# A change to a kernel

A Trainium2 kernel in Tile. Each change is traced through the code before it is run; then its result is given, and at the end why.

## The inputs

The reference program's inputs, by name, type and shape:

~~~text
x: float32 [4, 128, 96, 96]
L0_conv_in_proj_w: float32 [512, 32]
L0_conv_in_proj_b: float32 [512]
L0_conv_dw_w: float32 [256, 1, 5]
L0_conv_ssm_in_w: float32 [32, 256]
L0_conv_ssm_delta_w: float32 [32, 256]
L0_conv_ssm_delta_b: float32 [32]
L0_conv_ssm_b_w: float32 [32, 256]
L0_conv_ssm_b_b: float32 [32]
L0_conv_ssm_c_w: float32 [32, 256]
L0_conv_ssm_c_b: float32 [32]
L0_conv_ssm_d: float32 [32]
L0_conv_ssm_out_w: float32 [256, 32]
L0_conv_mix_w: float32 [256, 64]
L0_conv_mix_b: float32 [256]
L0_conv_out_proj_w: float32 [128, 256]
L0_conv_out_proj_b: float32 [128]
L0_conv_fuse_w: float32 [128, 512]
L0_conv_fuse_b: float32 [128]
~~~

## The kernel

This version passes the check below.

~~~python
from contextlib import ExitStack
import concourse.bass as bass
import concourse.tile as tile
from concourse import mybir
from concourse._compat import with_exitstack
from concourse.masks import make_identity
F32 = mybir.dt.float32
I32 = mybir.dt.int32
AF = mybir.ActivationFunctionType
ALU = mybir.AluOpType
P = 128
B, DIM, HH, WW = 4, 128, 96, 96
L = HH * WW
HID, MH, K = 256, 32, 5
GN_GROUPS, GN_EPS = 32, 1e-5
DMIN, DMAX = 0.999, 0.9999
MID, HALF = 0.99945, 0.00044998
PAD = K // 2
R = 4
LN = 16
NS = HH // LN
N = LN * WW // R
M = WW // R
LAG = 6
UB = 8
NP = NS * R
TURN = (1, 2, 3, 0)
@with_exitstack
def conv_preact_kernel(
    ctx: ExitStack,
    tc: tile.TileContext,
    xr: bass.AP,
    xs: bass.AP,
    small: bass.AP,
    fuse: bass.AP,
    main: bass.AP,
    out: bass.AP,
):
    nc = tc.nc
    wp = ctx.enter_context(tc.tile_pool(name="weights", bufs=1))
    big = ctx.enter_context(tc.tile_pool(name="big", bufs=1))
    sp = ctx.enter_context(tc.tile_pool(name="stats", bufs=2))
    ps = ctx.enter_context(tc.tile_pool(name="psum", bufs=1, space=bass.MemoryType.PSUM))
    dp = ctx.enter_context(tc.tile_pool(name="kept", bufs=1, space=bass.MemoryType.DRAM))
    acc = big.tile([P, R, HH, M], F32, name="acc")
    accf = acc.rearrange("p r h m -> p (r h m)")
    x_in = [big.tile([P, R, N + 1], F32, name=f"x_in{s}") for s in range(2)]
    phases = [
        (b, order, dirs)
        for b in range(B)
        for order, dirs in (("V", ((0, 2), (1, 3))), ("H", ((2, 0), (3, 1))))
    ]
    units = []
    for ph, (b, order, dirs) in enumerate(phases):
        for st in range(NS):
            for k, p in enumerate(TURN):
                for s in range(2):
                    units.append(
                        {
                            "b": b,
                            "order": order,
                            "lay": dirs[s][0],
                            "dir": dirs[s][1],
                            "st": st,
                            "step": ph * NS + st,
                            "p": p,
                            "s": s,
                            "end": k == R - 1,
                            "id": f"{ph}_{st}_{p}_{s}",
                        }
                    )
    NU = len(units)
    psum = ps.tile([P, 8, 512], F32, name="psum")
    SSM, TAPS, PROJ = 0, 0, (4, 5)
    FRONT = (7, 6, 2, 3)
    def bank(i):
        return psum[:, i, :]
    def mm(o, col, lhsT, rhs, start, stop):
        r = slice(32 * col, 32 * col + 32)
        nc.tensor.matmul(o[r, : rhs.shape[-1]], lhsT, rhs, start=start, stop=stop,
                         skip_group_check=True)
    gmeans = wp.tile([P, 2, P], F32, name="gmean")
    gmean = gmeans[:, 0, :]
    per = DIM // GN_GROUPS
    nc.gpsimd.memset(gmean, 1.0 / per)
    for base, step, mult in ((0, -per, 1), (per - 1, per, -1)):
        nc.gpsimd.affine_select(
            out=gmean,
            in_=gmean,
            compare_op=ALU.is_ge,
            fill=0.0,
            base=base,
            pattern=[[step, GN_GROUPS], [0, per]],
            channel_multiplier=mult,
        )
    for e in range(2):
        nc.gpsimd.tensor_copy(gmeans[:, 1, bass.ts(e, 64)], gmeans[:, 0, bass.ts(1 - e, 64)])
    gmask = wp.tile([P, 4], F32, name="gmask")
    nc.gpsimd.memset(gmask, 1.0)
    for base, step, mult in ((0, -MH, 1), (MH - 1, MH, -1)):
        nc.gpsimd.affine_select(
            out=gmask,
            in_=gmask,
            compare_op=ALU.is_ge,
            fill=0.0,
            base=base,
            pattern=[[step, 4]],
            channel_multiplier=mult,
        )
    SC = 384
    NSC = L // SC
    stats, free = {}, [FRONT[1]]
    def stats_of(b):
        if b not in stats:
            stats[b] = sp.tile([P, NSC, 6], F32, tag="bn", name=f"bn_{b}")
        return stats[b]
    def product(o, lhsT, rhs):
        for c in range(4):
            mm(o, c, lhsT[:, 32 * c : 32 * c + 32], rhs, True, True)
    def stats_first(b):
        mv = sp.tile([P, 2], F32, tag="mv", name=f"mv_{b}")
        nc.vector.bn_aggr(mv, stats[b].rearrange("p c s -> p (c s)"))
        yield
        pm = bank(free[0])
        product(pm[:, 0:1], gmean, mv[:, 0:1])
        mean = sp.tile([P, 1], F32, tag="mean", name=f"mean_{b}")
        nc.vector.tensor_copy(mean, pm[:, 0:1])
        dev = sp.tile([P, 1], F32, tag="dev", name=f"dev_{b}")
        nc.vector.tensor_sub(dev, mv[:, 0:1], mean)
        ex = sp.tile([P, 1], F32, tag="ex", name=f"ex_{b}")
        nc.vector.scalar_tensor_tensor(ex, dev, dev, mv[:, 1:2], ALU.mult, ALU.add)
        gm4 = sp.tile([P, 4], F32, tag="gm4", name=f"gm4_{b}")
        nc.vector.tensor_scalar_mul(gm4, gmask, mean)
        yield
        pv = bank(free[0])
        for e in range(2):
            product(pv[:, e : e + 1], gmeans[:, e, :], ex)
        var = sp.tile([P, 2], F32, tag="var", name=f"var_{b}")
        nc.vector.tensor_scalar_add(var, pv[:, 0:2], GN_EPS)
        inv = sp.tile([P, 2], F32, tag="inv", name=f"inv_{b}")
        std = sp.tile([P, 2], F32, tag="err", name="std")
        nc.scalar.activation(std, var, AF.Sqrt)
        nc.scalar.activation(first_table, std[:, 0:1], AF.Silu)
        nc.vector.reciprocal(inv, std)
        yield
        wns = sp.tile([P, 2, P], F32, tag="wn", name=f"wn_{b}")
        for e in range(2):
            nc.vector.tensor_scalar_mul(wns[:, e, :], w_in[:, e, :], inv[:, e : e + 1])
        wn = wns[:, 0, :]
        bn = sp.tile([P, 8], F32, tag="bnorm", name=f"bnorm_{b}")
        stats[b] = (wns, bn)
        yield
        pb = bank(free[0])
        product(pb[:, 0:4], wn, gm4)
        for g in range(4):
            for q in range(R):
                mm(pb[:, 4 + g : 5 + g], q, wn[0:32, 32 * g : 32 * g + 32], mean[0:32, :], True, True)
        nc.vector.tensor_sub(bn, b_in, pb[:, 0:8])
        nc.vector.tensor_scalar_mul(bn[:, 2:4], bn[:, 2:4], 0.5)
    def stats_finish(b):
        mv, mean, dev, ex, gm4, var, inv, err, wns, bn = (
            sp.tile([P] + shape, F32, tag=tag, name=f"{tag}_{b}")
            for tag, shape in (
                ("mv", [2]), ("mean", [1]), ("dev", [1]), ("ex", [1]), ("gm4", [4]), ("var", [2]),
                ("inv", [2]), ("err", [2]), ("wn", [2, P]), ("bnorm", [8]),
            )
        )
        wn, pm = wns[:, 0, :], bank(7)
        def newton():
            nc.gpsimd.tensor_mul(err, inv, inv)
            nc.gpsimd.tensor_mul(err, err, var)
            nc.gpsimd.tensor_scalar(err, err, -0.5, 1.5, ALU.mult, ALU.add)
            nc.gpsimd.tensor_mul(inv, inv, err)
        def gather():
            nc.vector.bn_aggr(mv, stats[b].rearrange("p c s -> p (c s)"))
        def means():
            product(pm[:, 0:1], gmean, mv[:, 0:1])
        def spreads():
            nc.vector.tensor_copy(mean, pm[:, 0:1])
            nc.gpsimd.tensor_sub(dev, mv[:, 0:1], mean)
            nc.gpsimd.tensor_mul(ex, dev, dev)
            nc.gpsimd.tensor_add(ex, ex, mv[:, 1:2])
            nc.gpsimd.tensor_scalar(gm4, gmask, mean, None, ALU.mult)
        def variances():
            for e in range(2):
                product(pm[:, e : e + 1], gmeans[:, e, :], ex)
        def guess():
            bits = inv.bitcast(I32)
            nc.vector.tensor_single_scalar(bits, var.bitcast(I32), 1, ALU.logical_shift_right)
            nc.vector.tensor_scalar(bits, bits, -1.0, float(0x5F3759DF), ALU.mult, ALU.add)
            newton()
        def scale_w():
            for e in range(2):
                nc.gpsimd.tensor_scalar(wns[:, e, :], w_in[:, e, :], inv[:, e : e + 1], None, ALU.mult)
        def biases():
            product(pm[:, 0:4], wn, gm4)
            for g in range(4):
                for q in range(R):
                    mm(pm[:, 4 + g : 5 + g], q, wn[0:32, 32 * g : 32 * g + 32], mean[0:32, :], True, True)
        def finish():
            nc.vector.tensor_sub(bn, b_in, pm[:, 0:8])
            nc.gpsimd.tensor_scalar(bn[:, 2:4], bn[:, 2:4], 0.5, None, ALU.mult)
            stats[b] = (wns, bn)
        return {
            (0, 0): gather,
            (1, 1): means,
            (1, 2): spreads,
            (2, 1): variances,
            (2, 2): lambda: nc.vector.tensor_scalar_add(var, pm[:, 0:2], GN_EPS),
            (3, 0): guess,
            (4, 0): newton,
            (5, 0): newton,
            (6, 0): scale_w,
            (7, 1): biases,
            (7, 2): finish,
        }
    def half(s):
        return slice(64 * s, 64 * s + 64)
    def fresh(step):
        return step * UB < NU and step % NS < NS // 2
    def load_front(step, s, r, q):
        if fresh(step):
            un = units[step * UB + s]
            nc.sync.dma_start(
                x_in[s][r, q, :], xs[un["b"], un["lay"], r, q, bass.ds(un["st"] * N, N + 1)]
            )
    def gate_at(un):
        return (un["p"] + PAD) % R, (un["p"] + PAD) // R
    def mirror(n):
        if n % NP < NP // 2:
            return None
        st, k = divmod(n % NP, R)
        return (NS - 1 - st) * R + TURN.index(R - 1 - TURN[k])
    def load_gate(i):
        if i < NU and mirror(i // 2) is None:
            un = units[i]
            q, _ = gate_at(un)
            nc.sync.dma_start(
                x_in[un["s"]][half(1 - un["s"]), q, :],
                xs[un["b"], un["lay"], half(1 - un["s"]), q, bass.ds(un["st"] * N, N + 1)],
            )
    def load(src, name, queue=nc.sync):
        t = wp.tile(list(src.shape), F32, tag=name, name=name)
        queue.dma_start(t, src)
        return t
    def load_x(chunks):
        for c, n in chunks:
            nc.sync.dma_start(accf[:, bass.ds(c * SC, n * SC)], xr[b0, :, bass.ds(c * SC, n * SC)])
            for e in range(c, c + n):
                nc.vector.bn_stats(stats_of(b0)[:, e, :], accf[:, bass.ts(e, SC)])
    rp = ctx.enter_context(tc.tile_pool(name="shared", bufs=1))
    def shared():
        return rp.tile([P, 16 * P], F32, tag="shared", name="shared")
    b0 = phases[0][0]
    mid = wp.tile([P, 1], F32, name="mid")
    nc.gpsimd.memset(mid, MID)
    first_table = wp.tile([P, 1], F32, name="first_table")
    nc.gpsimd.memset(first_table, 1.0)
    nc.scalar.activation(first_table, first_table, AF.Sqrt)
    w_small = load(small, "small", nc.scalar)
    load_x([(0, 1), (1, 1), (2, 1), (3, 2), (5, 2), (7, 3), (10, 4), (14, 4), (18, 4), (22, 2)])
    w_out_fuse = shared()
    nc.sync.dma_start(w_out_fuse[:, 0 : 2 * HID + 4 * P], fuse)
    w_main = load(main, "main")
    for s in range(2):
        load_front(0, s, half(s), slice(0, R))
    for i in range(UB):
        load_gate(i)
    w_dw = w_small[:, 0:64].rearrange("p (s g m) -> p s g m", s=2, g=4)
    b_in, w_tap, b_proj = w_small[:, 64:72], w_small[:, 72:77], w_small[:, 77:79]
    d_sb, b_mix, b_out, b_fuse = (w_small[:, a:b] for a, b in ((79, 80), (80, 82), (82, 83), (83, 84)))
    w_edge = w_small[:, 84:86]
    w_out = w_out_fuse[:, 0:HID]
    w_fuse = w_out_fuse[:, HID : HID + 4 * P].rearrange("p (d c) -> p d c", d=4)
    w_mix = w_out_fuse[:, HID + 4 * P : 2 * HID + 4 * P].rearrange("p (j c) -> p j c", j=2)
    w_of = w_out_fuse[:, 2 * HID + 4 * P :].rearrange("p (d j c) -> p d j c", d=4, j=2)
    w_in, w_proj = (
        w_main[:, bass.ts(e, HID)].rearrange("p (j c) -> p j c", j=2) for e in range(2)
    )
    w_so = w_main[:, bass.ts(2, HID)]
    def less_of(p):
        return 1 if p < 2 else 0
    def less_rows(s, p):
        low = 64 * ((less_of(p) + s + 1) % 2)
        return slice(low, low + 64)
    band = wp.tile([P, 2, R, 4, 32], F32, name="band")
    less = wp.tile([P, R, 4, 32], F32, name="less")
    w_fin = wp.tile([P, 4, 2, P], F32, name="w_fin")
    b_fin = wp.tile([P, 1], F32, name="b_fin")
    id32 = wp.tile([P, 32], F32, name="id32")
    ident = w_out_fuse[:, 2 * HID + 4 * P : 2 * HID + 5 * P]
    make_identity(nc, ident)
    for q in range(R):
        r = slice(32 * q, 32 * q + 32)
        nc.gpsimd.tensor_copy(id32[r, :], ident[r, r])
    for s in range(2):
        for p in range(R):
            for k in range(2):
                r, to = slice(0, P), band[:, s, p]
                if k == less_of(p):
                    r, to = less_rows(s, p), less[:, p]
                m = R * k - p + R - 1
                shape = [r.stop - r.start, 4, 32]
                nc.gpsimd.tensor_mul(
                    to[r],
                    id32[r].unsqueeze(1).broadcast_to(shape),
                    w_dw[r, s, :, m : m + 1].broadcast_to(shape),
                )
    nc.gpsimd.tensor_scalar_mul(b_proj[64:P, 0:1], b_proj[64:P, 0:1], 0.5)
    nc.gpsimd.tensor_scalar_mul(
        w_proj[:, :, 2 * MH : 3 * MH], w_proj[:, :, 2 * MH : 3 * MH], 0.5
    )
    wk = ctx.enter_context(tc.tile_pool(name="work", bufs=2))
    gates = [wk.tile([P, 2, 2, N], F32, tag=f"gate{e}", bufs=1, name=f"gate{e}") for e in range(2)]
    kept = [
        [dp.tile([P, 2, 2, N], F32, tag=f"kept{e}_{m}", name=f"kept{e}_{m}") for m in range(NP // 2)]
        for e in range(2)
    ]
    chunks = {}
    chunk_plan = {}
    for ph in range(0, 2 * B - 2, 2):
        singles = [ph * NP + t for t in range(NP) if t % R > 1]
        places = singles * 2
        if ph == 0:
            places = singles[2:] * 2 + [LAG - 1, NP - 4, NP - 3, NP - 2]
        for c, t in enumerate(sorted(places)):
            chunk_plan.setdefault(t, []).append((ph // 2 + 1, c))
    def chunks_of(t):
        return chunk_plan.get(t, [])
    def load_chunks(t):
        ahead = chunks_of(t - 1) + chunks_of(t) + chunks_of(t + 1)
        for b, c in ahead:
            if (b, c) not in loaded and len(chunks) < 3:
                loaded.add((b, c))
                chunks[b, c] = wk.tile([P, SC], F32, tag="xs", bufs=3, name=f"xs_{b}_{c}")
                nc.sync.dma_start(chunks[b, c], xr[b, :, bass.ts(c, SC)])
    loaded = set()
    def stats_chunks(t):
        for b, c in chunks_of(t):
            if (b, c) not in chunks:
                load_chunks(t)
            nc.vector.bn_stats(stats_of(b)[:, c, :], chunks.pop((b, c)))
    sils = {}
    kept_sil = [
        [dp.tile([P, 2, 2, N + 1], F32, tag=f"sil{e}_{g}", name=f"sil{e}_{g}") for g in range(R)]
        for e in range(2)
    ]
    def front(i, banks):
        for _ in front_parts(i, banks):
            pass
    def front_parts(i, banks, half=False):
        step, g = divmod(i, R)
        if step * UB >= NU:
            return
        st = step % NS
        if st in (NS // 2, NS // 2 + 1):
            sils[step] = sils[step - 1 - 2 * (st - NS // 2)]
        elif st == NS - 1 and g < 3:
            load_silu(step, (g + 1,))
        elif g == 0 and fresh(step):
            sils[step] = wk.tile([P, 2, 2, 4, N + 1], F32, tag="sil", name=f"sil_{step}")
        if fresh(step):
            yield from compute_front(step, g, banks, half)
        if st == 0:
            for j in range(2):
                edges(step, g, j, nc.gpsimd)
        after_front(step, g)
    def edges(step, g, j, engine):
        sil = sils[step]
        if j == 0:
            for s in range(2):
                engine.memset(sil[64 * s : 64 * s + 64, s, 0, g, 0:1], 0.0)
        elif g < 2:
            engine.memset(sil[:, :, 1, g, 0:1], 0.0)
    def after_front(step, g):
        if step % NS == NS - 2:
            for s in range(2):
                load_front(step + 2, s, half(s), slice(g, g + 1))
        elif step % NS < NS - 2:
            if g == R - 1:
                for s in range(2):
                    load_front(step + 1, s, slice(64 * s, 64 * s + 32), slice(0, R))
            for s in range(2):
                load_front(step + 1, s, slice(64 * s + 32, 64 * s + 64), slice(g, g + 1))
        if g == R - 1 and fresh(step):
            keep_lone(step)
        if step and step % NS == 0:
            keep_silu(step, g)
    def keep_silu(step, g):
        nc.sync.dma_start(kept_sil[step // NS % 2][g], sils[step][:, :, :, g, :])
    def load_silu(step, gs):
        if 0 in gs:
            sils[step] = wk.tile([P, 2, 2, 4, N + 1], F32, tag="sil", name=f"sil_{step}")
        for g in gs:
            nc.sync.dma_start(sils[step][:, :, :, g, :], kept_sil[step // NS % 2][g])
    def in_proj(step, g, s, j, bk):
        for c in range(4):
            in_proj_tile(step, g, s, j, bk, c)
    def in_proj_tile(step, g, s, j, bk, c):
        wn = stats[units[step * UB]["b"]][0]
        r = slice(64 * s + 32 * j, 64 * s + 32 * j + 32)
        m, q = (c, g) if j else (g, R - 1 - c if s else c)
        mm(bank(bk), c, wn[r, s, 32 * m : 32 * m + 32], x_in[s][r, q, :], True, True)
    def silu(step, g, s, j, bk):
        bn = stats[units[step * UB]["b"]][1]
        nc.scalar.activation(
            sils[step][:, s, j, g, :],
            bank(bk)[:, : N + 1],
            AF.Silu,
            bias=bn[:, 1:2] if j else bn[:, 4 + g : 5 + g],
        )
    def silu_both(step, g, j, b0):
        bn = stats[units[step * UB]["b"]][1]
        nc.scalar.activation(
            sils[step][:, :, j, g, :],
            psum[:, b0 : b0 + 2, : N + 1],
            AF.Silu,
            bias=bn[:, 1:2] if j else bn[:, 4 + g : 5 + g],
        )
    def compute_front(step, g, banks, half=False):
        parts = [(s, j) for s in range(2) for j in range(2)]
        for s, j in parts:
            in_proj(step, g, s, j, banks[2 * s + j])
        yield
        for s, j in parts:
            silu(step, g, s, j, banks[2 * s + j])
            if half and (s, j) == (0, 1):
                yield
    def gate(bi, s, j, to):
        un = units[bi]
        q, off = gate_at(un)
        r = slice(64 * (1 - s) + 32 * j, 64 * (1 - s) + 32 * j + 32)
        nc.tensor.matmul(bank(to)[:, :N], stats[un["b"]][0][r, s, :], x_in[s][r, q, off : off + N],
                         start=True, stop=True)
    def gate_tile(n, s, j, to, c):
        un = units[2 * n + s]
        q, off = gate_at(un)
        r = slice(64 * (1 - s) + 32 * j, 64 * (1 - s) + 32 * j + 32)
        mm(bank(to), c, stats[un["b"]][0][r, s, bass.ts(c, 32)], x_in[s][r, q, off : off + N],
           True, True)
    turning = (6, 0, 2)
    def ssm(bi, s):
        k = bi - NU + 8 + s
        return turning[k % 3] if bi >= NU - 8 else SSM + 2 * s
    def out_of(bi, s, j):
        z = tbs[bi]
        r = slice(64 * j + 32 * s, 64 * j + 32 * s + 32)
        nc.tensor.matmul(bank(ssm(bi, s) + j)[:, :N], w_so[r, bass.ts(j, P)], z[r, :],
                         start=(bi, s) not in seeded, stop=True, skip_group_check=True)
    def out_tile(bi, s, j, c):
        r = slice(64 * j + 32 * s, 64 * j + 32 * s + 32)
        mm(bank(ssm(bi, s) + j), c, w_so[r, bass.ds(j * P + 32 * c, 32)], tbs[bi][r, :], False, True)
    seeded = set()
    def under(bi, s):
        seeded.add((bi, s))
        nc.scalar.copy(psum[:, ssm(bi, s) : ssm(bi, s) + 2, :N], us[bi][:, s])
    def tanh_one(n, to, s, j, bk):
        bn = stats[units[2 * n]["b"]][1]
        nc.scalar.activation(
            to[:, s, j, :], bank(bk)[:, :N], AF.Tanh, bias=bn[:, 2 + j : 3 + j], scale=0.5
        )
    def tanh_into(n, to, j, source):
        bn = stats[units[2 * n]["b"]][1]
        nc.scalar.activation(to, source, AF.Tanh, bias=bn[:, 2 + j : 3 + j], scale=0.5)
    def keep(n):
        return kept[n // NP % 2][n % NP]
    old_gates = {}
    def tile_of(n):
        return gates[n % 2]
    def load_kept(n):
        m = mirror(n)
        if n % NP < 3 and 1 < n < NU // 2:
            nc.sync.dma_start(tile_of(n), kept[n // NP % 2][n % NP])
        if n < NU // 2 - R and m is not None:
            nc.sync.dma_start(tile_of(n), kept[n // NP % 2][m])
    def load_last(t):
        n = NU // 2 - R
        if t == n:
            lasts.append(wk.tile([P, 2, 2, 4, N + 1], F32, tag="sil", name="last_gates"))
        for e in ((0, 1), (), (2,), (3,))[t - n]:
            old_gates[n + e] = lasts[0][:, :, :, e, :N]
            nc.sync.dma_start(old_gates[n + e], kept[n // NP % 2][mirror(n + e)])
    lasts = []
    def gating(bi, s):
        v = units[bi + s]["v"] = us[bi][:, s]
        m = mirror(bi // 2)
        if m is None:
            g = tile_of(bi // 2)[:, s]
        else:
            g = old_gates.get(bi // 2, tile_of(bi // 2))[:, 1 - s, :, ::-1]
        pz = psum[:, ssm(bi, s) : ssm(bi, s) + 2, :N]
        if (bi, s) not in seeded:
            nc.vector.tensor_add(pz, pz, v)
        nc.vector.scalar_tensor_tensor(v, g, 1.0, pz, ALU.add, ALU.mult)
    us = {}
    def columns(step, sil, k):
        if fresh(step):
            return sil[..., k : k + N]
        return sil[..., 1 - k : 1 - k + N][..., ::-1]
    def blocks(step):
        return [sils[step][:, s if fresh(step) else 1 - s, 0] for s in range(2)]
    def conv(i, banks, alone=False):
        step, p = units[i]["step"], units[i]["p"]
        sil, k, b0 = blocks(step), less_of(p), min(banks)
        for s in range(2):
            for g in range(4):
                mm(bank(b0 + s), g, band[:, s, p, g, :], columns(step, sil[s][:, g, :], 1 - k),
                   True, alone)
    def alone(p):
        return p in (0, R - 1)
    edge_sil = [
        [dp.tile([4, 4, 32, N + 1], F32, tag=f"edge{e}_{st}", name=f"edge{e}_{st}") for st in range(NS // 2)]
        for e in range(2)
    ]
    lone = {}
    def edge_of(step):
        st = step % NS
        return edge_sil[step // NS % 2][st if fresh(step) else NS - 1 - st]
    def keep_lone(step):
        for e, r in enumerate((slice(96, P), slice(0, 32))):
            for s in range(2):
                nc.sync.dma_start(
                    edge_of(step)[2 * e + s].rearrange("g c n -> c g n"), sils[step][r, s, 0, :, :]
                )
    def load_lone(step):
        lone[step] = wk.tile([P, 4, N + 1], F32, tag="lone", bufs=1, name=f"lone_{step}")
        nc.sync.dma_start(lone[step], edge_of(step).rearrange("a g c n -> (g c) a n"))
    def add_lone(i, banks):
        step, p = units[i]["step"], units[i]["p"]
        k = less_of(p)
        if fresh(step):
            slots = lone[step][:, 0::3] if p else lone[step][:, 2:0:-1]
        else:
            slots = lone[step][:, 1:3] if p else lone[step][:, 3::-3]
        nc.vector.scalar_tensor_tensor(
            us[i][:, :, 0, :],
            columns(step, slots, k),
            w_edge[:, 1 - k : 2 - k],
            psum[:, banks[0] : banks[0] + 2, :N],
            ALU.mult,
            ALU.add,
        )
    def conv_less(i, banks, copy=True):
        step, p = units[i]["step"], units[i]["p"]
        sil, k, b0 = blocks(step), less_of(p), min(banks)
        for g in range(4):
            for s in range(2):
                r = less_rows(s, p)
                mm(bank(b0 + s), g, less[r, p, g, :], columns(step, sil[s][r, g, :], k),
                   False, True)
        if copy:
            copy_u(i, banks)
    def copy_u(i, banks):
        b0 = min(banks)
        if banks == PROJ:
            for s in range(2):
                nc.scalar.copy(us[i][:, s, 0, :], bank(b0 + s)[:, :N])
        else:
            nc.scalar.copy(us[i][:, :, 0, :], psum[:, b0 : b0 + 2, :N])
    def less_both(i, banks):
        step, p = units[i]["step"], units[i]["p"]
        sil, k = blocks(step), less_of(p)
        for g in range(4):
            for s in range(2):
                r = less_rows(s, p)
                mm(bank(banks[s]), g, less[r, p, g, :], columns(step, sil[s][r, g, :], k), False, True)
    def new_u(i):
        us[i] = wk.tile([P, 2, 2, N], F32, tag="u", bufs=LAG + 2, name=f"u_{units[i]['id']}")
    def taps(i, ks, first=None):
        un = units[i]
        step = un["step"]
        sil = sils[step][:, :, 1] if fresh(step) else sils[step][:, ::-1, 1, ::-1]
        part = psum[:, TAPS : TAPS + 2, :N]
        for k in ks:
            off, q = divmod(un["p"] + k, R)
            src = columns(step, sil[:, :, q, :], off)
            if k == 0 and first:
                first.tensor_scalar_mul(part, src, w_tap[:, 0:1])
            elif k == 0:
                nc.scalar.activation(part, src, AF.Copy, scale=w_tap[:, 0:1])
            else:
                nc.vector.scalar_tensor_tensor(
                    us[i][:, :, 1, :] if k == K - 1 else part,
                    src,
                    w_tap[:, k : k + 1],
                    part,
                    ALU.mult,
                    ALU.add,
                )
    scans, tbs, tms = {}, {}, {}
    qb, qc, qa, qs = (slice(MH * i, MH * (i + 1)) for i in range(4))
    def proj(i, banks, apart=False, between=None):
        step, p = units[i]["step"], units[i]["p"]
        if step not in scans:
            t0 = wk.tile([P, N, R], F32, tag="t0", name=f"t0_{step}")
            scans[step] = t0.rearrange("p n r -> p r n")
        ta = scans[step]
        tb = tbs[i] = wk.tile([P, N], F32, tag="t1", bufs=LAG + 1, name=f"t1_{units[i]['id']}")
        turns = [(e, j) for j in ((1, 0) if i else (0, 1)) for e in range(2)]
        apart = apart or not i
        for e, j in sorted(turns) if apart and i else turns:
            if i == 0 and (e, j) == (0, 0):
                first = front_parts(R, (5, 4, 2, 3), half=True)
                next(first)
                next(first)
                first_tap(2)
                for _ in first:
                    pass
            for c, cols in enumerate(((qb, qb, qa, qa), (qs, qs, qc, qc))[e]):
                first, end = (j == 0, j == 1) if apart else (j == 1, j == 0)
                mm(bank(banks[e]), c, w_proj[:, j, cols], us[i][:, c % 2, j, :], first, end)
        pa, pb = (bank(bk)[:, :N] for bk in banks)
        tm = tms[i] = wk.tile([P, N], F32, tag="tm", bufs=1, name=f"tm_{units[i]['id']}")
        nc.scalar.activation(tm, pa, AF.Tanh, bias=b_proj[:, 0:1])
        if between:
            between()
        nc.scalar.copy(tb[0:64, :], pb[0:64, :])
        by_scalar = i == NU - 2 or i > 2 * NP and i // 2 % NP == 7
        if by_scalar:
            nc.scalar.activation(
                ta[64:P, p, :], tm[64:P, :], AF.Identity, bias=mid[64:P, :], scale=HALF
            )
        nc.scalar.activation(tb[64:P, :], pb[64:P, :], AF.Tanh, bias=b_proj[64:P, 1:2])
        if not by_scalar:
            nc.gpsimd.tensor_scalar(*decay(i))
        nc.gpsimd.tensor_mul(ta[0:64, p, :], tb[0:64, :], tm[0:64, :])
    def decay(i):
        a = scans[units[i]["step"]][64:P, units[i]["p"], :]
        return (a, tms[i][64:P, :], HALF, MID, ALU.mult, ALU.add)
    def scale_s(i):
        s = tbs[i][0:64, :]
        nc.scalar.activation(s, s, AF.Copy, scale=d_sb[0:64, 0:1])
    def first_tap(i):
        if i < NU:
            taps(i, range(1))
    def scan(step, part):
        ta = scans[step]
        seq = ta.rearrange("p r n -> p (n r)")
        r = bass.ts(part, R * N // 2)
        if part:
            init = ta[64:P, R - 1, N // 2 - 1 : N // 2]
        elif units[step * UB]["st"] == 0:
            init = 0.0
        else:
            init = scans[step - 1][64:P, R - 1, N - 1 : N]
        nc.vector.tensor_tensor_scan(
            seq[64:P, r], seq[64:P, r], seq[0:64, r], init, ALU.mult, ALU.add
        )
    def outputs(i, copy=nc.gpsimd.tensor_copy, engine=nc.gpsimd, r=slice(0, N)):
        ta, tb, p = scans[units[i]["step"]], tbs[i], units[i]["p"]
        engine.tensor_mul(ta[0:64, p, r], tb[64:P, r], ta[64:P, p, r])
        engine.tensor_add(tb[0:64, r], ta[0:64, p, r], tb[0:64, r])
        if copy:
            copy(tb[64:P, :], tb[0:64, :])
    done, reload = [], []
    def planes(t, at):
        r, lines = at
        return t.rearrange("p (r h m) -> p r h m", r=R, m=M)[:, r, lines, :]
    def send():
        for b, at in done:
            nc.sync.dma_start(planes(out[b], at), planes(accf, at))
            if b + 1 < B:
                reload.append((b + 1, at))
        done.clear()
    def with_bias(bu):
        return bu["order"] == "H" and bu["st"] >= NS // 2
    def accumulate(bu, bk, adder=nc.gpsimd, last=False):
        b, s, p, st = bu["b"], bu["s"], bu["p"], bu["st"]
        py = bank(bk)
        direct, biased = last and (s == 1 or bu["order"] == "H"), with_bias(bu)
        for j in range(2):
            for c in range(4):
                mm(py, c, w_fin[:, bu["dir"], j, 32 * c : 32 * c + 32], bu["v"][:, j, :],
                   j == 0, j == 1)
        y = py[:, :N]
        if not direct:
            ys = wk.tile([P, N], F32, tag="ys", bufs=4, name=f"ys_{bu['id']}")
            if biased:
                nc.scalar.activation(ys, y, AF.Identity, bias=b_fin)
            else:
                nc.scalar.copy(ys, y)
            y = ys
        if s == 1:
            y, p, st = y[:, ::-1], R - 1 - p, NS - 1 - st
        if bu["order"] == "V":
            part = acc.rearrange("p r (m q) c -> p m q r c", q=R)[
                :, :, p, :, bass.ds(st * LN // R, LN // R)
            ]
            y = y.rearrange("p (c r m) -> p m r c", r=R, m=M)
        else:
            part = acc[:, p, bass.ts(st, LN), :]
            y = y.rearrange("p (h m) -> p h m", m=M)
        def add():
            if direct and biased:
                adder.scalar_tensor_tensor(part, y, b_fin, part, ALU.add, ALU.add)
            else:
                adder.tensor_add(part, y, part)
            k = TURN.index(bu["p"])
            if bu["order"] == "H" and bu["st"] >= NS // 2:
                lines = bass.ts(st, LN)
                if b + 1 == B and bu["st"] == NS - 1 and k > 1:
                    done.append((b, (slice(p, p + 1), lines)))
                elif k == 1:
                    done.append((b, (slice(1, 3), lines)))
                elif k == 3:
                    done.append((b, (slice(0, R, 3), lines)))
        return add
    later = {}
    def piece(t, place):
        later.pop((t % NP, place), lambda: None)()
    waiting, held = [], []
    def recurrence(t):
        i, k = 2 * t, t % R
        if k < 2 and 0 <= t // R - 1 < NU // UB:
            scan(t // R - 1, k)
        if 0 <= i - 10 < NU:
            outputs(i - 10)
    def head_banks(t):
        return PROJ if t % 2 or t >= LAG else FRONT[1::-1]
    early = [None]
    def pair(t):
        i = 2 * t
        banks = head_banks(t)
        if t == R:
            load_lone(1)
        if t:
            new_u(i)
            taps(i, range(1, K))
            single = alone(units[i]["p"])
            conv(i, banks, single)
            if single:
                add_lone(i, banks)
            else:
                conv_less(i, banks, False)
                for s in range(2):
                    nc.vector.tensor_copy(us[i][:, s, 0, :], bank(min(banks) + s)[:, :N])
            first_tap(i + 2)
            front(t + R, FRONT if banks == PROJ else (5, 4, 2, 3))
        recurrence(t)
        stats_chunks(t)
        load_chunks(t + 2)
        proj(i, banks)
        n, s = divmod(t, 2)
        if s == 0:
            early[0] = tile_of(n) if n < 2 else shared()[:, : 4 * N].rearrange(
                "p (s j n) -> p s j n", s=2, j=2
            )
        for j in range(2):
            gate(2 * n, s, j, 2 + j)
        for j in range(2):
            tanh_one(n, early[0], s, j, 2 + j)
        load_gate(2 * n + s + UB)
        for g in {0: (0, 1), 1: (2, 3)}.get(t, ()):
            keep_silu(0, g)
        if s:
            nc.sync.dma_start(kept[0][n], early[0])
        if t > 0:
            s = tbs[i - 2][0:64, :]
            nc.gpsimd.tensor_scalar(s, s, d_sb[0:64, 0:1], None, ALU.mult)
    def pair_on(t):
        i, k, n, end = 2 * t, t % R, t - LAG, NU // 2
        bi, last = 2 * n, t == end - 1
        late = n > 1 and (n - 1) % (NP * 2) == 0
        un = units[i]
        single = alone(un["p"])
        step, g = divmod(t + R, R)
        fronted, gated = fresh(step), None
        if mirror(n + 1) is None and (n + 1) % NP > 2:
            gated = n + 1
            to = tile_of(gated)
        elif t % NP in (17, 18, 19) and t + LAG + 1 < end:
            gated = t + LAG + 1
            shift = t % NP - 17
            if shift == 0:
                early[0] = shared()[:, : 5 * N].rearrange("p (e n) -> p e n", n=N)
            to = early[0]
        banks, w = (PROJ, FRONT[:2]) if fronted else ((6, 7), PROJ)
        adder = (nc.vector, True) if last else ()
        front(t + R, FRONT)
        if k == 0 and un["st"] == NS // 2:
            lone[un["step"]] = lone[un["step"] - 1]
        elif k == 0:
            load_lone(un["step"])
        if not fronted:
            under(bi, 1)
        if k in (1, 3) or late:
            for b, at in reload:
                nc.sync.dma_start(planes(accf, at), planes(xr[b], at))
            reload.clear()
        if t < end - 2:
            send()
        new_u(i)
        taps(i, range(1, K))
        conv(i, banks, single)
        if single:
            add_lone(i, banks)
        recurrence(t)
        piece(t, 0)
        stats_chunks(t)
        if t + 2 < end:
            load_chunks(t + 2)
        if fronted:
            under(bi, 1)
            under(bi, 0)
        for add in held:
            add()
        held.clear()
        def add_next(bk):
            if n:
                add = accumulate(waiting.pop(0), bk, *adder)
                held.append(add) if late or k == R - 1 and not last else add()
        add_next(w[0])
        if not fronted:
            if not single:
                conv_less(i, banks, False)
            under(bi, 0)
            if not single:
                copy_u(i, banks)
        add_next(w[1])
        if fronted:
            if not single:
                conv_less(i, banks)
            if t % NP == 20:
                scale_s(i - 4)
            scale_s(i - 2)
        def gate_of(s, j, bk):
            if gated is not None:
                gate(2 * gated, s, j, bk)
        gate_of(1, 1, 4)
        out_of(bi, 0, 0)
        out_of(bi, 0, 1)
        out_of(bi, 1, 1)
        gate_of(1, 0, 7)
        gate_of(0, 0, 6)
        out_of(bi, 1, 0)
        gate_of(0, 1, 5)
        piece(t, 1)
        for s in range(2):
            gating(bi, s)
            if s == 0 and gated is not None:
                for x, y in ((1, 4), (0, 5)):
                    if gated % NP > 2:
                        tanh_one(gated, to, x, 1, y)
                    else:
                        spot = to[:, (1 - x - shift) % 5]
                        tanh_into(gated, spot, 1, bank(y)[:, :N])
                        nc.sync.dma_start(keep(gated)[:, x, 1], spot)
        piece(t, 2)
        first_tap(i + 2)
        if gated is not None:
            if gated % NP > 2:
                both = to[:, :, 0]
            else:
                spot = 2 - shift
                both = to[:, spot : spot + 2]
            tanh_into(gated, both, 0, psum[:, 6:8, :N])
        if un["order"] == "V" and un["b"] + 1 < B and un["st"] == NS - 1 and k == R - 1:
            later.update(stats_finish(un["b"] + 1))
        if gated is not None:
            for s in range(2):
                load_gate(2 * gated + s + UB)
        if t % NP in (14, 15, 16, 17):
            for s in range(2):
                load_gate(2 * (t + 10) + s)
        if gated is not None:
            if gated % NP > 2:
                nc.sync.dma_start(keep(gated), to)
            else:
                nc.sync.dma_start(keep(gated)[:, :, 0], both)
        load_kept(n + 2)
        if last:
            for s in range(2):
                under(bi + 2, s)
            outputs(i - 8, None)
        proj(i, PROJ, not fronted)
        if not late:
            for add in held:
                add()
            held.clear()
        if not fronted and (t % NP != 19 or t + R >= end):
            scale_s(i - 2)
        waiting.extend(units[bi : bi + 2])
        if t >= end - 4:
            load_last(t)
        if not fronted and step % NS == NS - 2 and g == R - 1:
            load_silu(step + 1, (0,))
        if n % (NP * 2) == 0:
            send()
    def tail():
        first, end = NU // 2 - LAG, NU // 2
        wait = []
        def ssm_out(n):
            for s in range(2):
                for j in range(2):
                    out_of(2 * n, s, j)
        def z_copy(n):
            nc.scalar.copy(tbs[2 * n][64:P, :], tbs[2 * n][0:64, :])
        def gate_units(n):
            for s in range(2):
                gating(2 * n, s)
                under(2 * n + 2, s)
        def product(n, s, bk):
            if s == 0:
                accumulate(units[2 * n], bk)()
            else:
                wait.append(accumulate(units[2 * n + 1], bk, nc.vector, True))
        def add():
            wait.pop(0)()
            send()
        z_copy(first + 1)
        ssm_out(first)
        gate_units(first)
        adds = [accumulate(waiting.pop(0), bk) for bk in (4, 5)]
        scale_s(NU - 2)
        for part in range(2):
            scan(NU // UB - 1, part)
            outputs(2 * first + 4, None, r=bass.ts(part, N // 2))
        ssm_out(first + 1)
        outputs(2 * first + 8, None)
        for held_add in adds:
            held_add()
        gate_units(first + 1)
        outputs(2 * first + 6, None, nc.vector)
        outputs(2 * first + 10, None)
        product(first, 0, 4)
        product(first, 1, 5)
        z_copy(first + 2)
        product(first + 1, 0, 4)
        add()
        ssm_out(first + 2)
        for n in range(first + 2, end - 1):
            gate_units(n)
            z_copy(n + 1)
            product(n - 1, 1, 5)
            add()
            product(n, 0, 4)
            ssm_out(n + 1)
        send()
        last = 2 * (end - 1)
        half = N // 2
        for s in range(2):
            bu = units[last + s]
            v = us[last][:, s]
            g = old_gates[last // 2][:, 1 - s, :, ::-1]
            for e in range(2):
                r = bass.ts(e, half)
                pz = psum[:, ssm(last, s) : ssm(last, s) + 2, r]
                nc.vector.scalar_tensor_tensor(v[:, :, r], g[:, :, r], 1.0, pz, ALU.add, ALU.mult)
        spots = iter((5, 4, 2, 3, 7, 6))
        for i, s, e in ((-2, 1, 0), (-1, 0, 0), (-1, 0, 1), (-2, 1, 1), (-1, 1, 0), (-1, 1, 1)):
            i += NU // 2
            bu = units[2 * i + s]
            r = bass.ts(e, half)
            py = bank(next(spots))
            for j in range(2):
                for c in range(4):
                    mm(py, c, w_fin[:, bu["dir"], j, 32 * c : 32 * c + 32], us[2 * i][:, s, j, r],
                       j == 0, j == 1)
            y = py[:, :half]
            lines = bu["st"] * LN + e * LN // 2
            if s:
                lines = HH - lines - LN // 2
                y = y[:, ::-1]
            r = R - 1 - bu["p"] if s else bu["p"]
            part = acc[:, r, bass.ds(lines, LN // 2), :]
            y = y.rearrange("p (h m) -> p h m", m=M)
            if not with_bias(bu):
                nc.vector.tensor_add(part, y, part)
            else:
                nc.vector.scalar_tensor_tensor(part, y, b_fin, part, ALU.add, ALU.add)
            if s and bu["end"]:
                at = slice(r, r + 1), bass.ds(lines, LN // 2)
            elif e:
                at = slice(r, r + 1), bass.ts(NS - 1 - bu["st"] if s else bu["st"], LN)
            else:
                continue
            nc.sync.dma_start(planes(out[bu["b"]], at), planes(accf, at))
    def start():
        def filler(n):
            nc.tensor.matmul(
                bank(7)[:, :n], accf[:, bass.ds(10 * SC, P)], accf[:, bass.ds(10 * SC, n)],
                start=True, stop=True,
            )
        def outer(d, i, copy):
            for j in range(2):
                nc.tensor.matmul(
                    bank(i)[:, bass.ts(j, P)], w_out[:, bass.ts(j, P)], w_fuse[:, d, :],
                    start=True, stop=True,
                )
            copy(w_of[:, d].rearrange("p j c -> p (j c)"), bank(i)[:, : 2 * P])
        def inner(ds, i):
            for n, (d, j) in enumerate((d, j) for d in ds for j in range(2)):
                nc.tensor.matmul(
                    bank(i)[:, bass.ts(n, P)], w_mix[:, j, :], w_of[:, d, j, :],
                    start=n == 0, stop=True, skip_group_check=True,
                )
            to = w_fin[:, ds[0] : ds[-1] + 1].rearrange("p d j c -> p (d j c)")
            nc.vector.tensor_scalar_mul(to, bank(i), 0.5)
        pieces = stats_first(b0)
        for n in (512, 512, 512):
            filler(n)
        next(pieces)
        for n in (512, 512):
            filler(n)
        next(pieces)
        outer(0, 0, nc.scalar.copy)
        outer(1, 1, nc.scalar.copy)
        next(pieces)
        outer(2, 4, nc.scalar.copy)
        next(pieces)
        outer(3, 5, nc.vector.tensor_copy)
        filler(128)
        for _ in pieces:
            pass
        sils[0] = wk.tile([P, 2, 2, 4, N + 1], F32, tag="sil", name="sil_0")
        banks = ((2, 3), (6, 7), (0, 1), (4, 5)), ((2, 3), (6, 7), (4, 5), (2, 3))
        def burst(j, g):
            for s in range(2):
                in_proj(0, g, s, j, banks[j][TURN.index(g) if j else g][s])
        def silus(j, g):
            for s in range(2):
                silu(0, g, s, j, banks[j][TURN.index(g) if j else g][s])
            edges(0, g, j, nc.vector)
        def load_rows(j, r):
            for s in range(2):
                load_front(1, s, slice(64 * s + 32 * j, 64 * s + 32 * j + 32), r)
        for g in range(R):
            burst(0, g)
        silus(0, 0)
        burst(1, TURN[0])
        silus(0, 1)
        burst(1, TURN[1])
        silus(0, 2)
        inner((0, 1), 0)
        inner((2, 3), 1)
        for w in (w_of, w_fuse):
            for e in (2, 1):
                nc.gpsimd.tensor_add(w[:, 0:e], w[:, 0:e], w[:, e : 2 * e])
        load_rows(0, slice(0, R))
        load_rows(1, slice(TURN[0], TURN[0] + 1))
        silus(0, 3)
        new_u(0)
        burst(1, TURN[2])
        silus(1, TURN[0])
        taps(0, (0,), nc.vector)
        burst(1, TURN[3])
        load_rows(1, slice(TURN[1], R))
        load_rows(1, slice(0, TURN[0]))
        silus(1, TURN[1])
        taps(0, (1,))
        conv(0, head_banks(0))
        silus(1, TURN[2])
        taps(0, (2,))
        silus(1, TURN[3])
        conv_less(0, head_banks(0))
        taps(0, (3, 4))
        keep_lone(0)
        load_lone(0)
        pf = bank(3)
        terms = [(w_of[:, 0, j, :], b_mix[:, j : j + 1]) for j in range(2)] + [(w_fuse[:, 0, :], b_out)]
        for i, (lhsT, rhs) in enumerate(terms):
            nc.tensor.matmul(pf[:, 0:1], lhsT, rhs, start=(i == 0), stop=(i == len(terms) - 1))
        nc.scalar.activation(b_fin, pf[:, 0:1], AF.Identity, bias=b_fuse)
    with tc.manual_schedule(
        engines={
            nc.tensor.engine, nc.vector.engine, nc.scalar.engine, nc.gpsimd.engine, nc.sync.engine
        }
    ):
        start()
        for t in range(LAG):
            pair(t)
        for t in range(LAG, NU // 2):
            pair_on(t)
        tail()
_NAMES = ["xr", "xs", "small", "fuse", "main"]
def kernel(**inputs):
    import numpy as np
    import concourse.bacc as bacc
    from concourse.bass_utils import run_bass_kernel_spmd
    v = {k.removeprefix("L0_conv_"): np.asarray(a) for k, a in inputs.items()}
    x = v["x"]
    def halves(wT):
        return wT.reshape(2, P, -1).transpose(1, 0, 2)
    seq_h = x.reshape(B, DIM, L)
    seq_v = x.transpose(0, 1, 3, 2).reshape(B, DIM, L)
    seqs = np.stack([seq_v, seq_v[:, :, ::-1], seq_h, seq_h[:, :, ::-1]], axis=1)
    seqs[:, 1::2] = np.roll(seqs[:, 1::2], 64, axis=2)
    seqs = np.pad(seqs, ((0, 0), (0, 0), (0, 0), (PAD, PAD)))
    dw = np.pad(v["dw_w"].reshape(HID, K)[:P].reshape(4, 32, K), ((0, 0), (0, 0), (R - 1, R)))
    bb, cb, db = v["ssm_b_b"], v["ssm_c_b"], v["ssm_delta_b"]
    mix = np.zeros((P, 2, P), np.float32)
    for g in range(4):
        r = slice((g % 2) * 64, (g % 2) * 64 + 64)
        mix[r, g // 2, r] = v["mix_w"][g * 64 : (g + 1) * 64, :]
    w_in = v["in_proj_w"].reshape(4, P, 32).transpose(0, 2, 1).reshape(P, P)
    small = [
        np.stack([dw[..., q : q + 8] for q in range(R)])
        .transpose(0, 2, 1, 3)[[[0, 3], [1, 2], [2, 1], [3, 0]]]
        .transpose(0, 2, 1, 3, 4),
        v["in_proj_b"].reshape(4, P).T,
        np.tile(v["in_proj_b"][:P].reshape(4, 32).T, (R, 1)),
        v["dw_w"].reshape(HID, K)[P:],
        np.concatenate([bb, bb, db, db]),
        np.concatenate([cb, cb, cb, cb]),
        np.tile(v["ssm_d"], 4),
        v["mix_b"].reshape(2, P).T,
        v["out_proj_b"],
        v["fuse_b"],
        v["dw_w"].reshape(HID, K)[:P, [K - 1, 0]],
    ]
    fuse = [v["out_proj_w"], v["fuse_w"].reshape(DIM, 4, DIM).transpose(2, 1, 0), mix]
    main = [
        w_in,
        np.roll(w_in, 64, axis=0),
        halves(
            np.concatenate(
                [v["ssm_b_w"], v["ssm_c_w"], v["ssm_delta_w"], v["ssm_in_w"]], axis=0
            ).T
        ),
        np.tile(v["ssm_out_w"].T, (4, 1)),
    ]
    laid = {
        "xr": x.reshape(B, DIM, HH, M, R).transpose(0, 1, 4, 2, 3).reshape(B, DIM, L),
        "xs": seqs.reshape(B, 4, DIM, L // R + 1, R).transpose(0, 1, 2, 4, 3),
    }
    for name, parts in (("small", small), ("fuse", fuse), ("main", main)):
        laid[name] = np.concatenate([a.reshape(P, -1) for a in parts], axis=1)
    nc = bacc.Bacc(
        "TRN2", target_bir_lowering=False, num_devices=1, dynamic_dma_scratch_size=512
    )
    arrays, args = {}, []
    for name in _NAMES:
        a = np.ascontiguousarray(laid[name])
        arrays[f"in_{name}"] = a
        args.append(
            nc.dram_tensor(
                f"in_{name}", a.shape, mybir.dt.from_np(a.dtype), kind="ExternalInput"
            ).ap()
        )
    res = nc.dram_tensor("out_0", (B, DIM, L), F32, kind="ExternalOutput").ap()
    with tile.TileContext(nc) as tc:
        conv_preact_kernel(tc, *args, res)
    r = run_bass_kernel_spmd(nc, [arrays], core_ids=[0])
    y = r.results[0]["out_0"].reshape(B, DIM, R, HH, M)
    return np.ascontiguousarray(y.transpose(0, 1, 3, 4, 2)).reshape(B, DIM, HH, WW)
~~~

## The check

Each version is built for the chip and then run in the instruction-level simulator with its race detector on. The run must end, and the outputs must be finite and agree with the reference within bounds. A version can fail by a data race, a semaphore race, a deadlock, NaN or inf, wrong values, a read of memory that it has not written, or a refusal by the build. The simulator fills memory that was never written with NaN and refuses most reads of bytes that still belong to an earlier tile. Tile gives a tile its slot at its first write; tiles of one tag take their slots in the order in which the code first writes them, while other ready work may be reordered; a deadlock over slots is found when the kernel is built.

## Change 1, to the kernel above

~~~diff
--- before.py
+++ after.py
@@ -750,10 +750,12 @@
         for j in range(2):
             tanh_one(n, early[0], s, j, 2 + j)
         load_gate(2 * n + s + UB)
-        for g in {0: (0, 1), 1: (2, 3)}.get(t, ()):
+        if n == 2 and s:
+            nc.sync.dma_start(keep(n), early[0])
+        for g in {0: (0,), 1: (1,), 4: (2, 3)}.get(t, ()):
             keep_silu(0, g)
-        if s:
-            nc.sync.dma_start(kept[0][n], early[0])
+        if t > 3:
+            nc.sync.dma_start(keep(t - 4), tile_of(t - 4))
         if t > 0:
             s = tbs[i - 2][0:64, :]
             nc.gpsimd.tensor_scalar(s, s, d_sb[0:64, 0:1], None, ALU.mult)
~~~

### Trace

1. Hunk, in diff order, all inside `pair(t)`, t = 0..5.
 - `kept[0][n]` stores from `early[0]` at odd t are removed. Now only n = 2 at t = 5 stores `early[0]`, to `keep(2)`.
 - `keep_silu(0, g)` moves from {t0: 0,1; t1: 2,3} to {t0: 0; t1: 1; t4: 2,3}. It touches `sils[0]`, tag "sil", and DRAM `kept_sil[0][g]`.
 - `keep(t - 4) <- tile_of(t - 4)` is added at t = 4 and 5. It touches `gates[0]`, `gates[1]` and DRAM `kept[0][0..1]`.

2. Gate stores. Is each source written, and still intact, when stored? `early[0]` is `tile_of(n)` for n < 2, so `gates[0]` is filled by `tanh_one` at t = 0,1 and `gates[1]` at t = 2,3. At t = 4 `keep(0)` reads `gates[0]`, and at t = 5 `keep(1)` reads `gates[1]`. For n = 2, `early[0]` is the `shared()` view, filled at t = 4,5 and stored after the t = 5 tanh. `keep(n)` is `kept[n // NP % 2][n % NP]`, which for 0..2 is `kept[0][0..2]`, the same targets as before.

3. Does anything overwrite the gates first? The first such write is `load_kept(n + 2)` at t = 6 (n = 0), loading `gates[0]` from `kept[0][2]`. It is later in the code, and the tracked dependence on both `gates[0]` and `kept[0][2]` orders it. This part closes.

4. `keep_silu(0, 0)` at t = 0 and `keep_silu(0, 1)` at t = 1 read `sils[0][:, :, :, g, :]`. `start()` wrote all g through `silus(j, g)` and `edges`. Their consumer `load_silu(5, ...)` runs far later. Both are sound.

5. `keep_silu(0, 2)` and `(0, 3)` at t = 4: who owns that slot by then? Pool `wk` has `bufs=2`, and "sil" tiles give no override, so there are two slots. First writes in code order: `sils[0]` in `start()`; `sils[1]` through `front_parts(R, ...)` inside `proj(0)`; then `sils[2]` in `front(t + R, ...)` at t = 4. There i = 8, divmod gives step 2, g = 0, and `fresh(2)` is true (2 < 3), so `wk.tile(... tag="sil")` is made and `compute_front` writes it by `silu`. `sils[2]` therefore needs the slot of `sils[0]`.

6. In the old code the last use of `sils[0]` was in pairs 0..3: the conv and taps of step 0 (units 0..7, so t = 0..3), and the keeps at t = 0,1. `first_tap(8)` at t = 3 is already step 1. So the slot was free at t = 4. Now the reads by `keep_silu(0, 2)` and `(0, 3)` come after `front(8)` in the same pair. The slot's release depends on all accessors of `sils[0]`, so the first Silu of `sils[2]` on ScalarE waits for these two DMAs.

7. Can the two DMAs run ahead of that Silu? They sit on `nc.sync`, whose order is fixed, since `manual_schedule` lists the sync engine. In front of them in pair 4 is `load_gate(2 * n + s + UB)` with n = 2, s = 0, so unit 12: st 1, k = 2, p = 3, `gate_at` gives q = 1. Since `mirror(6)` is None it is issued, writing `x_in[0][64:128, 1, :]`.

8. Those bytes are read by `gate(4, 0, j, 2 + j)` in the same pair: unit 4 has p = 3, q = 1, rows 64:96 and 96:128. So `load_gate(12)` waits on these two matmuls, which write banks 2 and 3.

9. Banks 2 and 3 at t = 4: `head_banks(4)` is `FRONT[1::-1]` = (6, 7), not `PROJ`, so `front(8, (5, 4, 2, 3))` is used. `in_proj` puts s = 1, j = 0 into bank 2 and j = 1 into bank 3, and `silu` reads them into `sils[2]`. The gate matmul must wait until those Silus have read the banks.

10. The circle: Silu of `sils[2]` → release of `sils[0]` → `keep_silu(0, 2)` → behind `load_gate(12)` on sync → gate matmul of unit 4 → banks 2, 3 freed by the Silus of `front(8)`. ScalarE's order is fixed too, since `manual_schedule` lists the scalar engine, so no later activation gets past the blocked Silu either.

11. Could the outcome instead be stale data? That would need `sils[2]` to take bytes still owned by `sils[0]`; the release after all accessors forbids it, so waiting comes first. Space is unchanged: no tile or shape is added.

12. Forecast: the gate stores are sound, while the two late silu stores hold a slot that the same pair needs earlier. This is certain on the fixed order and is met at slot allocation during the build, as a deadlock.

Verdict before the run: it deadlocks (chance of passing: 3 in 100).

### Result

The version deadlocked.

~~~text
DeadlockException: Deadlock detected!
Tile sil_2_737 (needed by I-754, InstActivation from kernel.py::406) is waiting for a slot of tag 'sil' of pool 'work' (bufs=2); all of that tag's slots are held by sil_0_291, sil_1_439.
If the tiles on a line above must be live at the same time, raise bufs= for their tag or give some of them another tag.
  line 1143, in kernel: with tile.TileContext(nc) as tc:
~~~

## Trying a fix

Steps 5 to 10 found this fault. `sil_2_737`, first written by activation I-754, needs the slot of `sil_0_291`, while `sil_1_439` holds the other of `bufs=2`. The entry `4: (2, 3)` sets it off; both stores must be queued before `front(8)`.

~~~diff
--- before.py
+++ after.py
@@ -753,5 +753,5 @@
         if n == 2 and s:
             nc.sync.dma_start(keep(n), early[0])
-        for g in {0: (0,), 1: (1,), 4: (2, 3)}.get(t, ()):
+        for g in {0: (0,), 1: (1,), 3: (2, 3)}.get(t, ()):
             keep_silu(0, g)
         if t > 3:
~~~

At t = 3, `front(7)` still belongs to step 1, so both stores follow only work that already has slots. Their wait behind `load_gate(11)` ends with pair 3's gate matmuls, before `sils[2]` is first written at t = 4. No tile is added. The delayed gate stores still precede the refill at t = 6 and the overwrite at t = 8. The remaining risk is an unseen order on the sync queue, which looks small. Chance of passing: 95 in 100.

The patched version passed the check.

The run confirms that the gate stores and the spread silu stores pass together, though not on a chip. The patch cures the fault, giving up one pair of delay for groups 2 and 3. "both stores must be queued before `front(8)`" is too strong: the ring of steps 7 to 10 runs through `load_gate(12)`, so a place after `front(8)` but ahead of that load would break it too, untested.

## Why change 1 failed

The deciding rule is Tile's release of a slot: it comes only after every access to the tile that holds it, later stores included. The message bears this out by naming the holders; the path through the sync queue is read from the code. Before the change, the stores of all four groups stood in pairs 0 and 1, before the third "sil" tile asked for a slot.

On a chip. The build stops while the instructions are being ordered, so no program exists and nothing reaches a chip.

The trace in hindsight. The forecast was right. Step 5 decided it, and steps 6 to 10 closed the ring. Step 7 took the fixed sync order from the name `manual_schedule`, whose working is not printed; the deadlock agrees with it, but the message does not name the DMAs. The gate stores that steps 2 and 3 cleared remain in the patched version, so its run supports them. It also supports step 4, whose two stores at t = 0 and t = 1 are kept.

To carry over. When a store that reads a rotating tile is moved later, find the first write of the tile that reuses its slot, and check that the store is not queued behind work that this write must precede; a place before that write is the simple choice.
